# Epsilon add of the layer-norm inverse deviation on the Pool engine: operand form, constant set-up and semaphore waits

A Trainium2 kernel in raw Bass, reviewed for correctness before it was run.

## The reference

~~~python
import numpy as np
import jax
import jax.numpy as jnp
def _softmax(x, axis=-1):
    return jax.nn.softmax(x, axis=axis)
def _gelu(x):
    return jax.nn.gelu(x, approximate=True)
def _silu(x):
    return jax.nn.silu(x)
def _sigmoid(x):
    return jax.nn.sigmoid(x)
def _layernorm(x, axis=-1, eps=1e-05):
    m = jnp.mean(x, axis=axis, keepdims=True)
    v = jnp.var(x, axis=axis, keepdims=True)
    return (x - m) / jnp.sqrt(v + eps)
def _scatter_add(tgt, idx, src, axis=0):
    return tgt.at[idx].add(src)
def _segment_sum(src, seg, n):
    return jax.ops.segment_sum(src, seg, n)
kernel_name = 'mk_adj_preln_d2_adj_r2_2b9f6e'
def setup_inputs(seed: int=0):
    np.random.seed(seed)
    _w = jnp.asarray
    def _rec_inputs():
        import jax
        import jax.numpy as jnp
        _gk = jax.random.key(seed)
        x = -0.0005963 + 1.001 * jax.random.normal(jax.random.fold_in(_gk, 1), (3327, 256), jnp.float32)
        _a = jax.random.bernoulli(jax.random.fold_in(_gk, 2), 0.00480914, (3327, 3327))
        _a = jnp.logical_or(_a, jnp.swapaxes(_a, -1, -2))
        _a = jnp.logical_or(_a, jnp.eye(3327, dtype=bool))
        _af = _a.astype(jnp.float32)
        adj = _af
        return (x, adj)
    x, adj = _rec_inputs()
    def _L0_gnn_setup():
        import jax, jax.numpy as jnp
        import numpy as np
        N = 3072
        D_IN = 256
        D_OUT = 256
        DENSITY = 0.005
        key = jax.random.key(seed)
        ks = jax.random.split(key, 12)
        x = jax.random.normal(ks[0], (N, D_IN), dtype=jnp.float32)
        adj_a = (jax.random.uniform(ks[1], (N, N)) < DENSITY).astype(jnp.float32)
        adj_b = (jax.random.uniform(ks[2], (N, N)) < DENSITY).astype(jnp.float32)
        W_sa = jax.random.normal(ks[3], (D_IN, D_OUT), dtype=jnp.float32) * (1.414 / np.sqrt(D_IN + D_OUT))
        a_sa = jax.random.normal(ks[4], (1, 2 * D_OUT), dtype=jnp.float32) * (1.414 / np.sqrt(1 + 2 * D_OUT))
        stdv = 1.0 / np.sqrt(D_OUT)
        W_gcnb = jax.random.uniform(ks[5], (D_IN, D_OUT), minval=-stdv, maxval=stdv, dtype=jnp.float32)
        b_gcnb = jax.random.uniform(ks[6], (D_OUT,), minval=-stdv, maxval=stdv, dtype=jnp.float32)
        s = 1.0 / np.sqrt(2 * D_IN)
        Wa = jax.random.uniform(ks[7], (1, 2 * D_IN), minval=-s, maxval=s, dtype=jnp.float32)
        ba = jax.random.uniform(ks[8], (1,), minval=-s, maxval=s, dtype=jnp.float32)
        Wb = jax.random.uniform(ks[9], (1, 2 * D_IN), minval=-s, maxval=s, dtype=jnp.float32)
        bb = jax.random.uniform(ks[10], (1,), minval=-s, maxval=s, dtype=jnp.float32)
        return {'x': x, 'adj_a': adj_a, 'adj_b': adj_b, 'W_sa': W_sa, 'a_sa': a_sa, 'W_gcnb': W_gcnb, 'b_gcnb': b_gcnb, 'Wa': Wa, 'ba': ba, 'Wb': Wb, 'bb': bb}
    _L0_gnn_all = _L0_gnn_setup()
    _L0_gnn_in = {k: v for k, v in _L0_gnn_all.items() if k in ('W_sa', 'a_sa', 'W_gcnb', 'b_gcnb', 'Wa', 'ba', 'Wb', 'bb')}
    del _L0_gnn_all
    def _L1_gnn_setup():
        import jax, jax.numpy as jnp
        import numpy as np
        N = 8192
        D_IN = 256
        D_OUT = 256
        AVG_DEG = 32.0
        key = jax.random.key(seed)
        k1, k2, k3, k4 = jax.random.split(key, 4)
        p = AVG_DEG / N
        adjacency = (jax.random.uniform(k1, (N, N)) < p).astype(jnp.float32)
        adjacency = jnp.maximum(adjacency, adjacency.T)
        node_degree = jnp.sum(adjacency, axis=1, keepdims=True) + 1.0
        x = jax.random.normal(k2, (N, D_IN), dtype=jnp.float32)
        W = jax.random.normal(k3, (D_IN, D_OUT), dtype=jnp.float32) * (1.0 / np.sqrt(D_IN))
        b = jax.random.normal(k4, (D_OUT,), dtype=jnp.float32) * 0.01
        return {'x': x, 'adjacency': adjacency, 'node_degree': node_degree, 'W': W, 'b': b}
    _L1_gnn_all = _L1_gnn_setup()
    _L1_gnn_in = {k: v for k, v in _L1_gnn_all.items() if k in ('W', 'b')}
    del _L1_gnn_all
    return {'x': x, 'adj': adj, 'L0_gnn_W_sa': _L0_gnn_in['W_sa'], 'L0_gnn_a_sa': _L0_gnn_in['a_sa'], 'L0_gnn_W_gcnb': _L0_gnn_in['W_gcnb'], 'L0_gnn_b_gcnb': _L0_gnn_in['b_gcnb'], 'L0_gnn_Wa': _L0_gnn_in['Wa'], 'L0_gnn_ba': _L0_gnn_in['ba'], 'L0_gnn_Wb': _L0_gnn_in['Wb'], 'L0_gnn_bb': _L0_gnn_in['bb'], 'L1_gnn_W': _L1_gnn_in['W'], 'L1_gnn_b': _L1_gnn_in['b']}
def reference(x, adj, L0_gnn_W_sa, L0_gnn_a_sa, L0_gnn_W_gcnb, L0_gnn_b_gcnb, L0_gnn_Wa, L0_gnn_ba, L0_gnn_Wb, L0_gnn_bb, L1_gnn_W, L1_gnn_b):
    import jax
    import jax.numpy as jnp
    def _L0_gnn_ref(x, adj_a, adj_b, W_sa, a_sa, W_gcnb, b_gcnb, Wa, ba, Wb, bb):
        import jax, jax.numpy as jnp
        import numpy as np
        N = 3072
        D_IN = 256
        D_OUT = 256
        DENSITY = 0.005
        type_sum_a = adj_a @ x
        type_sum_b = adj_b @ x
        attn_a = jax.nn.sigmoid(jnp.concatenate([type_sum_a, x], axis=1) @ Wa.T + ba)
        attn_b = jax.nn.sigmoid(jnp.concatenate([type_sum_b, x], axis=1) @ Wb.T + bb)
        h = x @ W_sa
        Hd = h.shape[1]
        s_left = h @ a_sa[0, :Hd]
        s_right = h @ a_sa[0, Hd:]
        scores = s_left[:, None] + s_right[None, :]
        e = jnp.where(adj_a != 0, jnp.exp(-jax.nn.leaky_relu(scores, 0.01)), 0.0)
        attn = e / (jnp.sum(e, axis=1, keepdims=True) + 1e-05)
        x_a = attn @ h
        x_b = adj_b @ (x @ W_gcnb) + b_gcnb
        return jax.nn.sigmoid(attn_a * x_a + attn_b * x_b)
    def _L1_gnn_ref(x, adjacency, node_degree, W, b):
        import jax, jax.numpy as jnp
        import numpy as np
        N = 8192
        D_IN = 256
        D_OUT = 256
        AVG_DEG = 32.0
        n = adjacency.shape[0]
        a_hat = adjacency + jnp.eye(n, dtype=adjacency.dtype)
        dinv = jax.lax.rsqrt(node_degree)
        a_norm = dinv * a_hat * dinv
        pooled = a_norm @ x + x
        return jax.nn.relu(pooled @ W + b)
    deg = jnp.maximum((adj != 0).astype(jnp.float32).sum(-1), 1.0)
    h = jnp.maximum(_layernorm(x, axis=-1), 0.0)
    x = x + _L0_gnn_ref(h, adj, adj, L0_gnn_W_sa, L0_gnn_a_sa, L0_gnn_W_gcnb, L0_gnn_b_gcnb, L0_gnn_Wa, L0_gnn_ba, L0_gnn_Wb, L0_gnn_bb)
    h = jnp.maximum(_layernorm(x, axis=-1), 0.0)
    x = x + _L1_gnn_ref(h, adj, deg[..., None], L1_gnn_W, L1_gnn_b)
    return x
_drawn_inputs = setup_inputs
def setup_inputs(seed=0):
    import zlib
    import numpy as np
    out = dict(_drawn_inputs(seed))
    spreads = {}
    factors = {'L0_gnn_W_sa': 29.143,
     'L0_gnn_a_sa': 60.307,
     'L0_gnn_b_gcnb': 52.572,
     'L0_gnn_Wa': 4.933,
     'L1_gnn_b': 8.0}
    for name, (base, spread) in spreads.items():
        noise = np.random.default_rng([zlib.crc32(name.encode()), seed]).standard_normal(out[name].shape)
        drawn = base * np.exp(spread * noise) if base else spread * noise
        out[name] = jnp.asarray(drawn.astype(out[name].dtype))
    for name, factor in factors.items():
        out[name] = (out[name] * factor).astype(out[name].dtype)
    return out
~~~

## The kernel before

This version passed the check below.

~~~python
from contextlib import ExitStack
import concourse.bass as bass
from concourse import mybir
F32 = mybir.dt.float32
F16 = mybir.dt.float16
BF16 = mybir.dt.bfloat16
U32 = mybir.dt.uint32
ALU = mybir.AluOpType
ACT = mybir.ActivationFunctionType
P = 128
QUAD = 32
LN_EPS = 1e-5
SUM_EPS = 1e-5
SLOPE = 0.01
def gnn_kernel(nc, x, adj, W_sa, a_sa, W_g, b_g, Wa, ba, Wb, bb, W1, b1, out):
    N, D = x.shape
    PAIRS = -(-N // (2 * P))
    TILES = 2 * PAIRS
    QN = TILES * QUAD
    HALVES = D // P
    HW = D + 2
    ones_col = D
    GROUPS = [(0, 4), (4, 8), (8, PAIRS)]
    AGROUPS = [(0, 4), (4, 8), (8, PAIRS)]
    with ExitStack() as ctx:
        def sb(name, shape, dt=F32):
            return ctx.enter_context(nc.sbuf_tensor(name, shape, dt))
        def ps(name):
            return ctx.enter_context(nc.psum_tensor(name, [P, 512], F32))
        def sem(name):
            return ctx.enter_context(nc.semaphore(name))
        adjT_store = nc.dram_tensor("adjT_store", [PAIRS, P, PAIRS * 256], U32, kind="Internal").ap()
        xs = sb("xs", [P, TILES, D])
        h1 = [sb(f"h1_{l}", [P, TILES, HW], F16) for l in range(2)]
        h2 = [sb(f"h2_{l}", [P, TILES, D], F16) for l in range(2)]
        stage = sb("stage", [P, 2, 4, QN], BF16)
        adjT = sb("adjT", [P, PAIRS, 2, P, 2], BF16)
        Z = sb("Z", [P, PAIRS, 2, 2 * P])
        E2 = sb("E2", [P, PAIRS, 2, 2 * P], BF16)
        sl = sb("sl", [P, TILES * P])
        slp = sb("slp", [P, 2 * P])
        srw = sb("srw", [P, TILES, 4])
        sr99 = sb("sr99", [P, TILES])
        vr = sb("vr", [P, TILES])
        el = sb("el", [P, TILES])
        mv = sb("mv", [P, 2, 2, 2])
        bst = sb("bst", [P, 2, 2, 6])
        ve = sb("ve", [P, 2, 2])
        rstd = sb("rstd", [P, 2, 2])
        nmr = sb("nmr", [P, 2, 2])
        mhalf = sb("mhalf", [P, 2])
        hf = sb("hf", [P, 2, 2, D])
        hT = sb("hT", [P, 2, HALVES, 2 * P])
        ident = sb("ident", [P, P])
        wsa = sb("wsa", [P, HALVES, D])
        wg = sb("wg", [P, HALVES, HW])
        w1 = sb("w1", [P, HALVES, D])
        w4 = sb("w4", [P, HALVES, 4])
        wlrep = sb("wlrep", [P, HALVES, P])
        ones = sb("ones", [P, P])
        arep = sb("arep", [P, 2 * D])
        prod = sb("prod", [P, D])
        bias4 = sb("bias4", [P, 2, 4])
        bgrep = sb("bgrep", [P, D])
        b1rep = sb("b1rep", [P, D])
        Th = sb("Th", [P, 2, HW])
        AE = sb("AE", [P, 2, D])
        TTa = sb("TTa", [P, 2, HALVES, P])
        TTe = sb("TTe", [P, 2, HALVES, P])
        degm = sb("degm", [P, 2])
        dr = sb("dr", [P, TILES])
        drp = sb("drp", [P, 2])
        ssum = sb("ssum", [P, 2])
        rs = sb("rs", [P, 2])
        zg = sb("zg", [P, 2, 2])
        eg = sb("eg", [P, 2, 2])
        eg1 = sb("eg1", [P, 2, 2])
        gate = sb("gate", [P, 2, 2])
        ub = sb("ub", [P, 2, D])
        wm = sb("wm", [P, 2, D])
        wx = sb("wx", [P, 2, D])
        hp = sb("hp", [P, 2, D])
        osb = sb("osb", [P, 2, D])
        accE = [ps("accE0"), ps("accE1")]
        accA = [ps("accA0"), ps("accA1")]
        tp = ps("tp")
        dB = [ps("dB0"), ps("dB1")]
        dA = ps("dA")
        x_in = [sem(f"x_in{g}") for g in range(len(GROUPS))]
        w_in = sem("w_in")
        pads = sem("pads")
        consts = sem("consts")
        id0 = sem("id0")
        wprep = sem("wprep")
        wchain = sem("wchain")
        stats = [sem(f"stats_{l}") for l in range(2)]
        bnr = [sem(f"bnr_{l}") for l in range(2)]
        vplus = [sem(f"vplus_{l}") for l in range(2)]
        rstd_ok = [sem(f"rstd_ok_{l}") for l in range(2)]
        nmr_ok = [sem(f"nmr_ok_{l}") for l in range(2)]
        hf_ok = [sem(f"hf_ok_{l}") for l in range(2)]
        h1_ok = [sem(f"h1_ok_{l}") for l in range(2)]
        h2_ok = sem("h2_ok")
        hT_ps = sem("hT_ps")
        hT_ok = sem("hT_ok")
        proj = sem("proj")
        srw_ok = sem("srw_ok")
        sl_ok = sem("sl_ok")
        adj_in = sem("adj_in")
        tr_done = sem("tr_done")
        stored = sem("stored")
        a_done = sem("a_done")
        slp_ok = sem("slp_ok")
        vr_ok = sem("vr_ok")
        sr99_ok = sem("sr99_ok")
        pl_ok = sem("pl_ok")
        exp_ok = sem("exp_ok")
        mask_ok = sem("mask_ok")
        e2_ok = sem("e2_ok")
        unit_done = sem("unit_done")
        th_ok = sem("th_ok")
        deg_c = sem("deg_c")
        deg_ok = sem("deg_ok")
        tp_w = sem("tp_w")
        tp_ev = sem("tp_ev")
        db_ok = sem("db_ok")
        da_ok = sem("da_ok")
        rs_c = sem("rs_c")
        rs_ok = sem("rs_ok")
        ae_ok = sem("ae_ok")
        zg_ok = sem("zg_ok")
        eg_ok = sem("eg_ok")
        gate_c = sem("gate_c")
        gate_ok = sem("gate_ok")
        ub_ok = sem("ub_ok")
        wm_c = sem("wm_c")
        wm_ok = sem("wm_ok")
        wx_ok = sem("wx_ok")
        x1_c = sem("x1_c")
        x1_ok = sem("x1_ok")
        adj_ld = [sem(f"adj_ld{g}") for g in range(len(AGROUPS))]
        grp_done = [sem(f"grp_done{g}") for g in range(len(AGROUPS))]
        hp_ok = sem("hp_ok")
        pt_c = sem("pt_c")
        pool_ok = sem("pool_ok")
        drp_ok = sem("drp_ok")
        l1t_w = sem("l1t_w")
        l1t_ev = sem("l1t_ev")
        l1d_ok = sem("l1d_ok")
        ob_c = sem("ob_c")
        o_ok = sem("o_ok")
        o_out = sem("o_out")
        N_WDMA = 14
        block = ctx.enter_context(nc.Block())
        @block.sync
        def _(sp):
            sp.wait_ge(pads, 2)
            for g, (u0, u1) in enumerate(GROUPS):
                for b in range(4):
                    full = u1 if (b < 3 or u1 < PAIRS) else PAIRS - 1
                    src = bass.AP(x.tensor, (QN * b + 64 * u0) * D,
                                  [[2 * D, QUAD], [64 * D, full - u0], [1, 2 * D]])
                    dst = xs[32 * b:32 * b + 32, 2 * u0:2 * full, :].rearrange("p (u v) d -> p u (v d)", v=2)
                    sp.dma_start(dst, src).then_inc(x_in[g], 16)
                    if full < u1:
                        r0 = QN * b + 64 * full
                        src = bass.AP(x.tensor, r0 * D, [[2 * D, QUAD - 1], [1, 2 * D]])
                        dst = xs[96:96 + QUAD - 1, 2 * full:2 * u1, :].rearrange("p v d -> p (v d)")
                        sp.dma_start(dst, src).then_inc(x_in[g], 16)
                        src = bass.AP(x.tensor, (N - 1) * D, [[D, 1], [1, D]])
                        sp.dma_start(xs[P - 1:P, 2 * full, :], src).then_inc(x_in[g], 16)
            with sp.Fori(0, PAIRS) as q:
                sp.wait_ge(tr_done, q + 1)
                sp.dma_start(adjT_store[bass.ds(q, 1)].rearrange("a p n -> p (a n)"),
                             adjT[:].rearrange("p u e i v -> p (u e i v)").bitcast(U32)).then_inc(stored, 16)
            sp.wait_ge(stored, 16 * PAIRS)
            def load_pair(q):
                for g, (u0, u1) in enumerate(AGROUPS):
                    yield g, (adjT[:, u0:u1].rearrange("p u e i v -> p (u e i v)").bitcast(U32),
                              adjT_store[bass.ds(q, 1), :, 256 * u0:256 * u1].rearrange("a p n -> p (a n)"))
            sp.wait_ge(mask_ok, PAIRS * PAIRS)
            sp.wait_ge(a_done, TILES)
            for g, (dst, src) in load_pair(0):
                sp.dma_start(dst, src).then_inc(adj_ld[g], 16)
            with sp.Fori(0, PAIRS - 1) as q:
                for g, (dst, src) in load_pair(q + 1):
                    sp.wait_ge(grp_done[g], q + 1)
                    sp.dma_start(dst, src).then_inc(adj_ld[g], 16)
        @block.gpsimd
        def _(pool):
            pool.memset(ident[:], 0.0).then_inc(id0, 1)
            pool.memset(ones[:], 1.0).then_inc(consts, 1)
            pool.memset(mhalf[:], -0.5).then_inc(consts, 1)
            for l in range(2):
                pool.memset(h1[l][:, :, ones_col:HW], 1.0).then_inc(consts, 1)
            pool.wait_ge(id0, 1)
            pool.affine_select(out=ident[:], in_=ident[:], compare_op=ALU.not_equal, fill=1.0, base=0,
                               pattern=[[-1, P]], channel_multiplier=1).then_inc(consts, 1)
            def load_adj(q, last=False):
                n = 0
                for b in range(4):
                    w = QN if b < 3 else QN - 1
                    for e in range(2):
                        short = last and e == 1
                        base = q * (64 * N) + (e * N + QN * b)
                        dst = stage[32 * b:32 * b + 32, e]
                        src = bass.AP(adj.tensor, base, [[2 * N, QUAD], [QN * N, 3 if short else 4], [1, w]])
                        pool.dma_start(dst[:, 0:3 if short else 4, 0:w], src).then_inc(adj_in, 16)
                        n += 1
                        if short:
                            src = bass.AP(adj.tensor, base + 3 * QN * N, [[2 * N, QUAD - 1], [1, w]])
                            pool.dma_start(dst[0:QUAD - 1, 3, 0:w], src).then_inc(adj_in, 16)
                            n += 1
                return n
            def inv_std(i, par, l):
                if l:
                    pool.wait_ge(nmr_ok[0], PAIRS)
                pool.wait_ge(stats[l], i + 1)
                pool.tensor_scalar(ve[:, par], mv[:, par, :, 1], LN_EPS, None, ALU.add).then_inc(vplus[l], 1)
                pool.wait_ge(vplus[l], i + 1)
                if l:
                    pool.wait_ge(h2_ok, PAIRS + i)
                elif i >= 2:
                    pool.wait_ge(hf_ok[0], 2 * (i - 1))
                pool.tensor_tensor(rstd[:, par], ve[:, par], mhalf[:], ALU.pow).then_inc(rstd_ok[l], 1)
            def first_part(i, par, l, dst):
                pool.wait_ge(hf_ok[l], 2 * i + 2)
                pool.tensor_copy(dst, hf[:, par]).then_inc(h1_ok[l], 1)
            def later_h(q):
                inv_std(q, 0, 1)
                first_part(q, 0, 1, h1[1][:, bass.ds(2 * q, 2), 0:D])
            pool.wait_ge(pads, 1)
            load_adj(0)
            for i in range(PAIRS + 2):
                if i < PAIRS:
                    inv_std(i, i % 2, 0)
                if i >= 2:
                    first_part(i - 2, i % 2, 0, h1[0][:, 2 * (i - 2):2 * (i - 1), 0:D])
            pool.wait_ge(tr_done, 1)
            load_adj(1)
            with pool.Fori(0, PAIRS - 3) as q:
                pool.wait_ge(tr_done, q + 2)
                load_adj(q + 2)
                later_h(q)
            pool.wait_ge(tr_done, PAIRS - 1)
            pool.memset(stage[:, 1, 3, :], 0.0).then_inc(pads, 1)
            pool.wait_ge(pads, 3)
            load_adj(PAIRS - 1, last=True)
            later_h(PAIRS - 3)
            later_h(PAIRS - 2)
            later_h(PAIRS - 1)
            def self_h(q):
                pool.tensor_tensor(hp[:], h1[1][:, bass.ds(2 * q, 2), 0:D], h2[1][:, bass.ds(2 * q, 2), :],
                                   ALU.add).then_inc(hp_ok, 1)
            pool.wait_ge(h2_ok, 2 * PAIRS)
            self_h(0)
            with pool.Fori(0, PAIRS - 1) as q:
                pool.wait_ge(pool_ok, 2 * q + 2)
                self_h(q + 1)
        @block.scalar
        def _(act):
            def wdma(dst, src, scattered=False):
                act.dma_start(dst, src, allow_slow_non_contiguous=scattered).then_inc(w_in, 16)
            rep = lambda t, off, n: bass.AP(t.tensor, off, [[0, P], [1, n]])
            wdma(wsa[:], W_sa.rearrange("(h p) o -> p h o", p=P))
            wdma(arep[:], rep(a_sa, 0, 2 * D))
            for k, w in enumerate((Wa, Wb)):
                wdma(w4[:, :, 1 + k], w[0, D:2 * D].rearrange("(h p) -> p h", p=P), True)
                wdma(wg[:, :, D + k], w[0, 0:D].rearrange("(h p) -> p h", p=P), True)
            wdma(wg[:, :, 0:D], W_g.rearrange("(h p) o -> p h o", p=P))
            wdma(bgrep[:], rep(b_g, 0, D))
            for e in range(2):
                wdma(bias4[:, e, 1:2], rep(ba, 0, 1))
                wdma(bias4[:, e, 2:3], rep(bb, 0, 1))
            wdma(w1[:], W1.rearrange("(h p) o -> p h o", p=P))
            wdma(b1rep[:], rep(b1, 0, D))
            def norm(i, par, l, src):
                if l:
                    act.wait_ge(hT_ps, PAIRS)
                act.wait_ge(nmr_ok[l], i + 1)
                for e in range(2):
                    act.activation(hf[:, par, e], src[:, e], ACT.Relu, bias=nmr[:, par, e:e + 1],
                                   scale=rstd[:, par, e:e + 1]).then_inc(hf_ok[l], 1)
            for i in range(PAIRS + 2):
                if i < PAIRS:
                    act.wait_ge(x_in[[g for g, (a, b) in enumerate(GROUPS) if a <= i < b][0]],
                                16 * (4 if i < GROUPS[-1][0] else 6))
                    if i >= 2:
                        act.wait_ge(h2_ok, i - 1)
                        act.wait_ge(hT_ps, i - 1)
                    norm(i, i % 2, 0, xs[:, 2 * i:2 * i + 2])
                j = i - 1
                if 0 <= j < PAIRS:
                    act.wait_ge(hT_ps, j + 1)
                    if j >= 2:
                        act.wait_ge(proj, 2 * (j - 1))
                    act.activation(hT[:, j % 2], [tp, dA][j % 2][:].rearrange("p (h n) -> p h n", h=HALVES),
                                   ACT.Copy).then_inc(hT_ok, 1)
                j = i - 2
                if 0 <= j < PAIRS:
                    act.wait_ge(proj, 2 * j + 2)
                    act.activation(sl[:, 2 * P * j:2 * P * (j + 1)], dB[j % 2][:, 0:2 * P],
                                   ACT.Copy).then_inc(sl_ok, 1)
            act.wait_ge(sl_ok, PAIRS)
            act.wait_ge(srw_ok, PAIRS)
            act.activation(vr[:], srw[:, :, 0], ACT.Exp, scale=-SLOPE).then_inc(vr_ok, 1)
            act.activation(el[:], srw[:, :, 3], ACT.Exp, scale=SLOPE).then_inc(vr_ok, 1)
            act.wait_ge(sr99_ok, 1)
            def leaky(m, u, fresh):
                if not fresh:
                    act.wait_ge(unit_done, (m - 1) * PAIRS + (u + 1))
                for v in range(2):
                    t = 2 * u + v
                    ins = act.activation(Z[:, u, v], slp[:], ACT.Relu, bias=sr99[:, t:t + 1], scale=1.0 - SLOPE)
                ins.then_inc(pl_ok, 1)
            def expo(m, u):
                act.wait_ge(pl_ok, m * PAIRS + (u + 1))
                act.activation(Z[:, u], Z[:, u], ACT.Exp, scale=-1.0).then_inc(exp_ok, 1)
            def sums_out(m):
                for e in range(2):
                    act.wait_ge(a_done, 2 * m + (e + 1))
                    if e == 0:
                        act.wait_ge(deg_ok, m)
                        act.wait_ge(tp_w, 2 * m)
                    act.activation(Th[:, e, 0:D + 1], accA[e][:, 0:D + 1], ACT.Copy).then_inc(th_ok, 1)
            def turned_a(m):
                act.wait_ge(tp_w, 2 * m + 1)
                act.wait_ge(db_ok, m)
                act.activation(TTa[:].rearrange("p e h i -> p (e h i)"), tp[:], ACT.Copy).then_inc(tp_ev, 1)
            def attn_out(q):
                act.wait_ge(rs_ok, q + 1)
                for e in range(2):
                    act.activation(AE[:, e], accE[e][:, 0:D], ACT.Copy, scale=rs[:, e:e + 1]).then_inc(ae_ok, 1)
            def turned_e(q):
                act.wait_ge(tp_w, 2 * q + 2)
                act.activation(TTe[:].rearrange("p e h i -> p (e h i)"), tp[:], ACT.Copy).then_inc(tp_ev, 1)
            def gate_exp(q):
                act.wait_ge(zg_ok, q + 1)
                act.activation(eg[:], zg[:], ACT.Exp, scale=-1.0).then_inc(eg_ok, 1)
            def gated_b(q):
                act.wait_ge(gate_ok, q + 1)
                act.wait_ge(db_ok, q + 1)
                for e in range(2):
                    act.activation(ub[:, e], dB[e][:, 0:D], ACT.Copy, scale=gate[:, e, 1:2]).then_inc(ub_ok, 1)
            def sigm_exp(q):
                act.wait_ge(wm_ok, 2 * q + 2)
                act.activation(wx[:], wm[:], ACT.Exp, scale=-1.0).then_inc(wx_ok, 1)
            def norm_later(q):
                act.wait_ge(x1_ok, q + 1)
                act.wait_ge(h2_ok, PAIRS + q)
                norm(q, 0, 1, xs[:, bass.ds(2 * q, 2)])
            def layer0(m, q):
                act.activation(slp[:], sl[:, bass.ds(m * (2 * P), 2 * P)], ACT.Copy).then_inc(slp_ok, 1)
                act.wait_ge(slp_ok, m + 1)
                for u in range(PAIRS + 1):
                    if u < PAIRS:
                        leaky(m, u, q is None)
                    if u >= 1:
                        expo(m, u - 1)
                    if q is not None:
                        if u == 1:
                            attn_out(q)
                        if u == 2:
                            gate_exp(q)
                        if u == 4:
                            turned_e(q)
                        if u == 5:
                            gated_b(q)
                        if u == 8:
                            sigm_exp(q)
                        if u == 11:
                            norm_later(q)
                    if u == 9:
                        sums_out(m)
                    if u == 12:
                        turned_a(m)
            layer0(0, None)
            with act.Fori(0, PAIRS - 1) as q:
                layer0(q + 1, q)
            last = PAIRS - 1
            attn_out(last)
            gate_exp(last)
            turned_e(last)
            gated_b(last)
            sigm_exp(last)
            norm_later(last)
            def turned_p(q):
                act.wait_ge(l1t_w, q + 1)
                act.activation(TTa[:].rearrange("p e h i -> p (e h i)"), tp[:], ACT.Copy).then_inc(l1t_ev, 1)
            def store_out(q, rows=QUAD):
                for b in range(4):
                    k = rows if b == 3 else QUAD
                    dst = bass.AP(out.tensor, (QN * b) * D + q * (64 * D), [[2 * D, k], [1, 2 * D]])
                    act.dma_start(dst, osb[32 * b:32 * b + k].rearrange("p e d -> p (e d)")).then_inc(o_out, 16)
            turned_p(0)
            with act.Fori(0, PAIRS - 1) as q:
                act.wait_ge(o_ok, q + 1)
                store_out(q)
                turned_p(q + 1)
            act.wait_ge(o_ok, PAIRS)
            store_out(PAIRS - 1, QUAD - 1)
            dst = bass.AP(out.tensor, (N - 1) * D, [[D, 1], [1, D]])
            act.dma_start(dst, osb[P - 1:P, 0, :]).then_inc(o_out, 16)
            act.wait_ge(o_out, 64 * PAIRS + 16)
        @block.tensor
        def _(pe):
            def transposes(dst, src):
                for e in range(2):
                    for h in range(HALVES):
                        ins = pe.transpose(dst[:, (e * HALVES + h) * P:(e * HALVES + h + 1) * P],
                                           src[:, e, h * P:(h + 1) * P], ident[:])
                return ins
            def adj_tile(u, v, e, l, first, last):
                w = adjT[:, u, e, :, v]
                t = 2 * u + v
                pe.matmul(accA[e][:, 0:D + 1], w, h1[l][:, t, 0:D + 1], start=first, stop=False)
                return pe.matmul(accA[e][:, 0:D], w, h2[l][:, t, :], start=False, stop=last)
            pe.wait_ge(consts, 5)
            for i in range(PAIRS + 3):
                if i < PAIRS:
                    pe.wait_ge(hf_ok[0], 2 * i + 2)
                    if i >= 2:
                        pe.wait_ge(hT_ok, i - 1)
                    dst = [tp, dA][i % 2]
                    for h in range(HALVES):
                        for e in range(2):
                            ins = pe.transpose(dst[:, (2 * h + e) * P:(2 * h + e + 1) * P],
                                               hf[:, i % 2, e, h * P:(h + 1) * P], ident[:])
                    ins.then_inc(hT_ps, 1)
                j = i - 1
                if 0 <= j < PAIRS:
                    if j == 0:
                        pe.wait_ge(wprep, 1)
                    pe.wait_ge(hT_ok, j + 1)
                    if j >= 2:
                        pe.wait_ge(srw_ok, j - 1)
                        pe.wait_ge(sl_ok, j - 1)
                    for e in range(2):
                        for h in range(HALVES):
                            ins = pe.matmul(accE[j % 2][:, 4 * e:4 * e + 4], hT[:, j % 2, h, e * P:(e + 1) * P],
                                            w4[:, h, :], start=(h == 0), stop=(h == HALVES - 1))
                    ins.then_inc(proj, 1)
                    for h in range(HALVES):
                        ins = pe.matmul(dB[j % 2][:, 0:2 * P], wlrep[:, h, :], hT[:, j % 2, h, :],
                                        start=(h == 0), stop=(h == HALVES - 1))
                    ins.then_inc(proj, 1)
                j = i - 3
                if 0 <= j < PAIRS:
                    if j == 0:
                        pe.wait_ge(tr_done, 1)
                    pe.wait_ge(h1_ok[0], j + 1)
                    pe.wait_ge(h2_ok, j + 1)
                    for v in range(2):
                        for e in range(2):
                            last = j == PAIRS - 1 and v == 1
                            ins = adj_tile(j, v, e, 0, j == 0 and v == 0, last)
                            if last:
                                ins.then_inc(a_done, 1)
            def adj_part(m, e):
                if e == 0:
                    pe.wait_ge(tr_done, m + 1)
                pe.wait_ge(th_ok, 2 * m + (e - 1))
                for u in range(PAIRS):
                    for v in range(2):
                        t = 2 * u + v
                        ins = adj_tile(u, v, e, 0, t == 0, t == TILES - 1)
                ins.then_inc(a_done, 1)
            def unit(m, u):
                pe.wait_ge(e2_ok, m * PAIRS + (u + 1))
                for v in range(2):
                    t = 2 * u + v
                    for e in range(2):
                        zhi = Z[:, u, v, e * P:(e + 1) * P].bitcast(BF16).rearrange("p (i w) -> p i w", w=2)[:, :, 1]
                        zlo = E2[:, u, v, e * P:(e + 1) * P]
                        pe.matmul(accE[e][:, 0:D + 1], zhi, h1[0][:, t, 0:D + 1], start=(t == 0), stop=False)
                        pe.matmul(accE[e][:, 0:D], zhi, h2[0][:, t, :], start=False, stop=False)
                        ins = pe.matmul(accE[e][:, 0:D + 1], zlo, h1[0][:, t, 0:D + 1], start=False,
                                        stop=(t == TILES - 1))
                ins.then_inc(unit_done, 1)
            def turn_a(m):
                pe.wait_ge(th_ok, 2 * m + 2)
                pe.wait_ge(tp_ev, 2 * m)
                transposes(tp, Th).then_inc(tp_w, 1)
            def dense_b(m):
                pe.wait_ge(tp_ev, 2 * m + 1)
                pe.wait_ge(ub_ok, 2 * m)
                for e in range(2):
                    for h in range(HALVES):
                        ins = pe.matmul(dB[e][:, 0:HW], TTa[:, e, h, :], wg[:, h, :], start=(h == 0),
                                        stop=(h == HALVES - 1))
                ins.then_inc(db_ok, 1)
            def turn_e(q):
                pe.wait_ge(ae_ok, 2 * q + 2)
                pe.wait_ge(tp_ev, 2 * q + 1)
                transposes(tp, AE).then_inc(tp_w, 1)
            def dense_a(q):
                pe.wait_ge(tp_ev, 2 * q + 2)
                pe.wait_ge(h2_ok, PAIRS + q)
                for e in range(2):
                    for h in range(HALVES):
                        ins = pe.matmul(dA[:, e * D:(e + 1) * D], TTe[:, e, h, :], wsa[:, h, :],
                                        start=(h == 0), stop=(h == HALVES - 1))
                ins.then_inc(da_ok, 1)
            def layer0(m, q):
                if q is not None:
                    adj_part(m, 0)
                    turn_e(q)
                    adj_part(m, 1)
                    dense_a(q)
                for u in range(PAIRS):
                    unit(m, u)
                    if u == 9:
                        turn_a(m)
                dense_b(m)
            pe.wait_ge(w_in, 16 * N_WDMA)
            pe.wait_ge(srw_ok, PAIRS)
            pe.wait_ge(sl_ok, PAIRS)
            layer0(0, None)
            with pe.Fori(0, PAIRS - 1) as q:
                layer0(q + 1, q)
            turn_e(PAIRS - 1)
            dense_a(PAIRS - 1)
            def group(m, g):
                pe.wait_ge(adj_ld[g], 16 * m + 16)
                u0, u1 = AGROUPS[g]
                pe.wait_ge(h2_ok, PAIRS + u1)
                pe.wait_ge(h1_ok[1], u1)
                for u in range(u0, u1):
                    for v in range(2):
                        for e in range(2):
                            t = 2 * u + v
                            ins = adj_tile(u, v, e, 1, t == 0, t == TILES - 1)
                ins.then_inc(grp_done[g], 1)
            def turn_p(q):
                pe.wait_ge(pool_ok, 2 * q + 2)
                transposes(tp, AE).then_inc(l1t_w, 1)
            def dense_p(q):
                pe.wait_ge(l1t_ev, q + 1)
                for e in range(2):
                    for h in range(HALVES):
                        ins = pe.matmul(dA[:, e * D:(e + 1) * D], TTa[:, e, h, :], w1[:, h, :],
                                        start=(h == 0), stop=(h == HALVES - 1))
                ins.then_inc(l1d_ok, 1)
            pe.wait_ge(th_ok, TILES)
            for g in range(3):
                group(0, g)
            def layer1(q, first=False):
                pe.wait_ge(pool_ok, 2 * q + 2)
                group(q + 1, 0)
                turn_p(q)
                group(q + 1, 1)
                group(q + 1, 2)
                if not first:
                    pe.wait_ge(o_ok, q)
                dense_p(q)
            layer1(0, True)
            with pe.Fori(1, PAIRS - 1) as q:
                layer1(q)
            turn_p(PAIRS - 1)
            pe.wait_ge(o_ok, PAIRS - 1)
            dense_p(PAIRS - 1)
        @block.vector
        def _(dve):
            dve.memset(stage[96:P, :, :, QN - 1:QN], 0.0).then_inc(pads, 1)
            dve.memset(xs[96:P, TILES - 1, :], 0.0).then_inc(pads, 1)
            dve.memset(bias4[:, :, 0:1], 0.0)
            dve.memset(bias4[:, :, 3:4], 0.0).then_inc(wchain, 1)
            def pair_stats(i, par, l, src):
                if l:
                    dve.wait_ge(nmr_ok[0], PAIRS)
                    dve.wait_ge(x1_ok, i + 1)
                for e in range(2):
                    ins = dve.bn_stats(bst[:, par, e], src[:, e])
                ins.then_inc(bnr[l], 1)
                if l:
                    dve.wait_ge(nmr_ok[0], PAIRS)
                dve.wait_ge(bnr[l], i + 1)
                for e in range(2):
                    ins = dve.bn_aggr(mv[:, par, e], bst[:, par, e])
                ins.then_inc(stats[l], 1)
            def pair_nmr(i, par, l):
                dve.wait_ge(rstd_ok[l], i + 1)
                dve.scalar_tensor_tensor(out=nmr[:, par], in0=mv[:, par, :, 0], scalar=-1.0, in1=rstd[:, par],
                                         op0=ALU.mult, op1=ALU.mult).then_inc(nmr_ok[l], 1)
            def second_part(i, par, l, first, dst):
                dve.wait_ge(h1_ok[l], i + 1)
                dve.tensor_tensor(dst, hf[:, par], first, ALU.subtract).then_inc(h2_ok, 1)
            def turn_adj():
                for e in range(2):
                    src = stage[:, e].bitcast(U32).rearrange("p b (u r) -> p b u r", r=QUAD)
                    dst = adjT[:, :, e].rearrange("p u (b c) v -> p b u (c v)", b=4).bitcast(U32)
                    ins = dve.transpose(dst, src)
                ins.then_inc(tr_done, 1)
            def weights():
                dve.wait_ge(w_in, 16 * N_WDMA)
                n = 1
                for h in range(HALVES):
                    for k, dst in enumerate((w4[:, h, 3:4], w4[:, h, 0:1])):
                        dve.tensor_tensor_reduce(out=prod[:], in0=wsa[:, h, :], in1=arep[:, k * D:(k + 1) * D],
                                                 scale=1.0, scalar=0.0, op0=ALU.mult, op1=ALU.add,
                                                 accum_out=dst).then_inc(wchain, 1)
                        n += 1
                        dve.wait_ge(wchain, n)
                dve.wait_ge(consts, 5)
                for h in range(HALVES):
                    ins = dve.tensor_scalar(wlrep[:, h, :], ones[:], w4[:, h, 3:4], None, ALU.mult)
                ins.then_inc(wprep, 1)
            for i in range(PAIRS + 4):
                if i < PAIRS:
                    g = [g for g, (a, b) in enumerate(GROUPS) if a <= i < b][0]
                    dve.wait_ge(x_in[g], 16 * (4 if g < len(GROUPS) - 1 else 6))
                    if i >= 2:
                        dve.wait_ge(nmr_ok[0], i - 1)
                    pair_stats(i, i % 2, 0, xs[:, 2 * i:2 * i + 2])
                if i == 0:
                    weights()
                j = i - 1
                if 0 <= j < PAIRS:
                    if j >= 2:
                        dve.wait_ge(hf_ok[0], 2 * (j - 1))
                    pair_nmr(j, j % 2, 0)
                j = i - 2
                if 0 <= j < PAIRS:
                    second_part(j, j % 2, 0, h1[0][:, 2 * j:2 * j + 2, 0:D], h2[0][:, 2 * j:2 * j + 2])
                if i == 2:
                    dve.wait_ge(adj_in, 16 * 8)
                    turn_adj()
                j = i - 4
                if 0 <= j < PAIRS:
                    dve.wait_ge(proj, 2 * j + 1)
                    dve.tensor_tensor(srw[:, 2 * j:2 * j + 2, :],
                                      accE[j % 2][:, 0:8].rearrange("p (e k) -> p e k", k=4), bias4[:],
                                      ALU.add).then_inc(srw_ok, 1)
            dve.wait_ge(srw_ok, PAIRS)
            dve.tensor_scalar(sr99[:], srw[:, :, 0], 1.0 - SLOPE, None, ALU.mult).then_inc(sr99_ok, 1)
            dve.wait_ge(vr_ok, 2)
            def mask(m, u):
                dve.wait_ge(exp_ok, m * PAIRS + (u + 1))
                for v in range(2):
                    t = 2 * u + v
                    ins = dve.scalar_tensor_tensor(out=Z[:, u, v], in0=adjT[:, u, :, :, v].rearrange("p e i -> p (e i)"),
                                                   scalar=vr[:, t:t + 1], in1=Z[:, u, v], op0=ALU.mult, op1=ALU.mult)
                ins.then_inc(mask_ok, 1)
            def split(m, u):
                dve.wait_ge(mask_ok, m * PAIRS + (u + 1))
                hi = Z[:, u].bitcast(BF16).rearrange("p v (i w) -> p v i w", w=2)[:, :, :, 1]
                dve.tensor_tensor(E2[:, u], Z[:, u], hi, ALU.subtract).then_inc(e2_ok, 1)
            def degrees(m):
                dve.wait_ge(th_ok, 2 * m + 2)
                dve.tensor_scalar(degm[:], Th[:, :, ones_col], 1.0, None, ALU.max).then_inc(deg_c, 1)
                dve.wait_ge(deg_c, m + 1)
                dve.reciprocal(dr[:, bass.ds(2 * m, 2)], degm[:]).then_inc(deg_ok, 1)
            def row_sums(q):
                dve.wait_ge(unit_done, q * PAIRS + PAIRS)
                for e in range(2):
                    ins = dve.scalar_tensor_tensor(out=ssum[:, e:e + 1], in0=el[:, bass.ds(2 * q + e, 1)],
                                                   scalar=SUM_EPS, in1=accE[e][:, ones_col:ones_col + 1],
                                                   op0=ALU.mult, op1=ALU.add)
                ins.then_inc(rs_c, 1)
                dve.wait_ge(rs_c, q + 1)
                dve.reciprocal(rs[:], ssum[:]).then_inc(rs_ok, 1)
            def gate_args(q):
                dve.wait_ge(db_ok, q + 1)
                for e in range(2):
                    ins = dve.tensor_tensor(zg[:, e:e + 1], dB[e][:, D:HW].rearrange("p (a k) -> p a k", a=1),
                                            srw[:, bass.ds(2 * q + e, 1), 1:3], ALU.add)
                ins.then_inc(zg_ok, 1)
            def gates(q):
                dve.wait_ge(eg_ok, q + 1)
                dve.tensor_scalar(eg1[:], eg[:], 1.0, None, ALU.add).then_inc(gate_c, 1)
                dve.wait_ge(gate_c, q + 1)
                dve.reciprocal(gate[:], eg1[:]).then_inc(gate_ok, 1)
            def mix(q):
                dve.wait_ge(ub_ok, 2 * q + 2)
                dve.wait_ge(da_ok, q + 1)
                for e in range(2):
                    dve.scalar_tensor_tensor(out=wm[:, e], in0=bgrep[:], scalar=gate[:, e, 1:2], in1=ub[:, e],
                                             op0=ALU.mult, op1=ALU.add).then_inc(wm_c, 1)
                for e in range(2):
                    dve.wait_ge(wm_c, 2 * q + (e + 1))
                    dve.scalar_tensor_tensor(out=wm[:, e], in0=dA[:, e * D:(e + 1) * D],
                                             scalar=gate[:, e, 0:1], in1=wm[:, e], op0=ALU.mult,
                                             op1=ALU.add).then_inc(wm_ok, 1)
            def residual(q):
                dve.wait_ge(h2_ok, PAIRS + q)
                dve.wait_ge(wx_ok, q + 1)
                dve.tensor_scalar(wm[:], wx[:], 1.0, None, ALU.add).then_inc(x1_c, 1)
                dve.wait_ge(x1_c, 2 * q + 1)
                dve.reciprocal(wx[:], wm[:]).then_inc(x1_c, 1)
                dve.wait_ge(x1_c, 2 * q + 2)
                dve.tensor_tensor(xs[:, bass.ds(2 * q, 2)], xs[:, bass.ds(2 * q, 2)], wx[:],
                                  ALU.add).then_inc(x1_ok, 1)
                pair_stats(q, 0, 1, xs[:, bass.ds(2 * q, 2)])
            def later_second(q):
                second_part(q, 0, 1, h1[1][:, bass.ds(2 * q, 2), 0:D], h2[1][:, bass.ds(2 * q, 2)])
            def layer0(m, q, adj_count):
                if q is not None:
                    dve.wait_ge(adj_in, adj_count)
                    dve.wait_ge(a_done, 2 * m)
                    dve.wait_ge(stored, 16 * m)
                    dve.wait_ge(mask_ok, m * PAIRS)
                    turn_adj()
                    row_sums(q)
                for u in range(PAIRS + 1):
                    if u < PAIRS:
                        mask(m, u)
                    if u >= 1:
                        split(m, u - 1)
                    if q is not None:
                        if u == 0:
                            gate_args(q)
                        if u == 2:
                            gates(q)
                        if u == 6:
                            mix(q)
                        if u == 8:
                            residual(q)
                        if u == 10:
                            pair_nmr(q, 0, 1)
                        if u == 12:
                            later_second(q)
                    if u == 11:
                        degrees(m)
            layer0(0, None, 0)
            with dve.Fori(0, PAIRS - 2) as q:
                layer0(q + 1, q, q * 128 + 256)
            layer0(PAIRS - 1, PAIRS - 2, 128 * PAIRS + 64)
            last = PAIRS - 1
            row_sums(last)
            gate_args(last)
            gates(last)
            mix(last)
            residual(last)
            pair_nmr(last, 0, 1)
            later_second(last)
            def pooled(m):
                dve.wait_ge(grp_done[-1], m + 1)
                dve.wait_ge(hp_ok, m + 1)
                dve.tensor_copy(drp[:], dr[:, bass.ds(2 * m, 2)]).then_inc(drp_ok, 1)
                for e in range(2):
                    dve.tensor_tensor(wm[:, e], accA[e][:, 0:D], hp[:, e], ALU.add).then_inc(pt_c, 1)
                dve.wait_ge(drp_ok, m + 1)
                for e in range(2):
                    dve.wait_ge(pt_c, 2 * m + (e + 1))
                    dve.scalar_tensor_tensor(out=AE[:, e], in0=wm[:, e], scalar=drp[:, e:e + 1], in1=hp[:, e],
                                             op0=ALU.mult, op1=ALU.add).then_inc(pool_ok, 1)
            def output(q, first=False):
                dve.wait_ge(l1d_ok, q + 1)
                dve.tensor_tensor(wx[:], dA[:].rearrange("p (e d) -> p e d", e=2),
                                  bass.AP(b1rep[:].tensor, 0, [[D, P], [0, 2], [1, D]]), ALU.add).then_inc(ob_c, 1)
                dve.wait_ge(ob_c, q + 1)
                if not first:
                    dve.wait_ge(o_out, 64 * q)
                dve.scalar_tensor_tensor(out=osb[:], in0=wx[:], scalar=0.0, in1=xs[:, bass.ds(2 * q, 2)],
                                         op0=ALU.max, op1=ALU.add).then_inc(o_ok, 1)
            pooled(0)
            dve.wait_ge(l1t_w, 1)
            pooled(1)
            output(0, True)
            with dve.Fori(1, PAIRS - 1) as q:
                dve.wait_ge(l1t_w, q + 1)
                pooled(q + 1)
                output(q)
            output(PAIRS - 1)
_INS = ['x', 'adj', 'L0_gnn_W_sa', 'L0_gnn_a_sa', 'L0_gnn_W_gcnb', 'L0_gnn_b_gcnb', 'L0_gnn_Wa', 'L0_gnn_ba',
        'L0_gnn_Wb', 'L0_gnn_bb', 'L1_gnn_W', 'L1_gnn_b']
def kernel(**inputs):
    import numpy as _np
    import concourse.bacc as _bacc
    from concourse import mybir as _mybir
    from concourse.bass_utils import run_bass_kernel_spmd as _run
    nc = _bacc.Bacc("TRN2", target_bir_lowering=False, num_devices=1)
    arrays, args = {}, []
    for name in _INS:
        a = _np.ascontiguousarray(inputs[name])
        arrays[f"in_{name}_dram"] = a
        args.append(nc.dram_tensor(f"in_{name}_dram", a.shape, _mybir.dt.from_np(a.dtype), kind="ExternalInput").ap())
    shape = inputs['x'].shape
    args.append(nc.dram_tensor("out_0_dram", shape, _mybir.dt.float32, kind="ExternalOutput").ap())
    gnn_kernel(nc, *args)
    r = _run(nc, [arrays], core_ids=[0])
    return r.results[0]["out_0_dram"]
~~~

## The change

The change turns the Pool engine's `mv + LN_EPS` from a `tensor_scalar` with an immediate into a `tensor_tensor` add against a constant tile `lneps`, the same instruction kind as the power step after it. The tile is filled once with the other constants, and the `consts` totals awaited by PE and DVE rise from 5 to 6. It also drops the layer-1 wait on `nmr_ok[0]` in `inv_std`, because the `stats[1]` wait already carries that order.

~~~diff
--- before.py
+++ after.py
@@ -48,8 +48,9 @@
         ve = sb("ve", [P, 2, 2])
         rstd = sb("rstd", [P, 2, 2])
         nmr = sb("nmr", [P, 2, 2])
         mhalf = sb("mhalf", [P, 2])
+        lneps = sb("lneps", [P, 2])
         hf = sb("hf", [P, 2, 2, D])
         hT = sb("hT", [P, 2, HALVES, 2 * P])
         ident = sb("ident", [P, P])
         wsa = sb("wsa", [P, HALVES, D])
@@ -190,8 +191,9 @@
         def _(pool):
             pool.memset(ident[:], 0.0).then_inc(id0, 1)
             pool.memset(ones[:], 1.0).then_inc(consts, 1)
             pool.memset(mhalf[:], -0.5).then_inc(consts, 1)
+            pool.memset(lneps[:], LN_EPS).then_inc(consts, 1)
             for l in range(2):
                 pool.memset(h1[l][:, :, ones_col:HW], 1.0).then_inc(consts, 1)
             pool.wait_ge(id0, 1)
             pool.affine_select(out=ident[:], in_=ident[:], compare_op=ALU.not_equal, fill=1.0, base=0,
@@ -212,12 +214,10 @@
                             pool.dma_start(dst[0:QUAD - 1, 3, 0:w], src).then_inc(adj_in, 16)
                             n += 1
                 return n
             def inv_std(i, par, l):
-                if l:
-                    pool.wait_ge(nmr_ok[0], PAIRS)
                 pool.wait_ge(stats[l], i + 1)
-                pool.tensor_scalar(ve[:, par], mv[:, par, :, 1], LN_EPS, None, ALU.add).then_inc(vplus[l], 1)
+                pool.tensor_tensor(ve[:, par], mv[:, par, :, 1], lneps[:], ALU.add).then_inc(vplus[l], 1)
                 pool.wait_ge(vplus[l], i + 1)
                 if l:
                     pool.wait_ge(h2_ok, PAIRS + i)
                 elif i >= 2:
@@ -414,9 +414,9 @@
                 w = adjT[:, u, e, :, v]
                 t = 2 * u + v
                 pe.matmul(accA[e][:, 0:D + 1], w, h1[l][:, t, 0:D + 1], start=first, stop=False)
                 return pe.matmul(accA[e][:, 0:D], w, h2[l][:, t, :], start=False, stop=last)
-            pe.wait_ge(consts, 5)
+            pe.wait_ge(consts, 6)
             for i in range(PAIRS + 3):
                 if i < PAIRS:
                     pe.wait_ge(hf_ok[0], 2 * i + 2)
                     if i >= 2:
@@ -600,9 +600,9 @@
                                                  scale=1.0, scalar=0.0, op0=ALU.mult, op1=ALU.add,
                                                  accum_out=dst).then_inc(wchain, 1)
                         n += 1
                         dve.wait_ge(wchain, n)
-                dve.wait_ge(consts, 5)
+                dve.wait_ge(consts, 6)
                 for h in range(HALVES):
                     ins = dve.tensor_scalar(wlrep[:, h, :], ones[:], w4[:, h, 3:4], None, ALU.mult)
                 ins.then_inc(wprep, 1)
             for i in range(PAIRS + 4):
~~~

## The check

The check is the build for the chip, then a run in the instruction-level simulator with its race detector on. The run must end, and the outputs must be finite and agree with the reference within bounds. The ways it can end:

A. it passes
B. a data race: two accesses to the same memory (SBUF, PSUM or DRAM) that nothing orders, a PSUM bank conflict among them
C. a semaphore race: a wait that different increments can meet, or an increment or clear that is not ordered with a wait and can change what the wait sees
D. deadlock or hang: instructions wait on each other for ever, whether the build finds the cycle, the simulator stops, or the run times out
E. NaN or inf turns up in an output or on the way
F. wrong values: finite, but they differ from the reference by more than the check allows
G. a read of memory that was never written or still holds another tile's data, or an access out of bounds
H. the build refuses the kernel: no space, an operand or instruction that the hardware rules do not allow, or a check of the builder such as low-precision accumulation
I. the chip stops the program with an error

## The review, before the run

With N = 3327 and D = 256, PAIRS = 13, TILES = 26 and QN = 832.

**Removed wait, `pool.wait_ge(nmr_ok[0], PAIRS)`.** It guarded the first layer-1 write of `ve[:, 0]` against the Pool power step of layer-0 pair 12, which reads `ve[:, 0]`.
- Before `later_h(0)`, Pool has run `first_part(12)`, which waits `hf_ok[0] >= 26`.
- ACT makes that increment after `nmr_ok[0] >= 13`, and DVE's `pair_nmr(12)` waited `rstd_ok[0] >= 13`. The old read is therefore complete.
- `stats[1] >= 1` gives the same order, since layer-1 `pair_stats` still waits `nmr_ok[0]`.
- For q >= 1, `first_part(q-1)` waits `hf_ok[1] >= 2q`, which follows `rstd_ok[1] >= q`. Safe.

**`rstd` and `mv`.** The `rstd` overwrite keeps `h2_ok >= PAIRS + i` in layer 1 and `hf_ok[0]` in layer 0. The `mv` read is still behind `stats[l] >= i + 1`. Safe.

**`consts` counts.** The increments are `ones`, `mhalf`, `lneps`, two `h1` column fills and the `affine_select`, which makes 6. PE and DVE both wait for 6, so no increment is missing and none can stand in for another. Safe.

**`lneps`, the new buffer.** Its writer is `pool.memset(lneps[:], LN_EPS).then_inc(consts, 1)`. Its reader is `pool.tensor_tensor(ve[:, par], mv[:, par, :, 1], lneps[:], ALU.add)`, also on Pool. Pool never waits on `consts`; only PE and DVE do. At trip i = 0 the waits that Pool has passed before this read are:
- `id0 >= 1`, raised by the `ident` memset. That is issued before the `lneps` memset and says nothing about it.
- `pads >= 1`, raised by a DVE memset.
- `stats[0] >= 1`, raised by DVE's `bn_aggr` for pair 0. Its chain is DVE memsets, `pads >= 2` on SP, the x DMAs, `x_in[0] >= 64`, `bn_stats`, `bn_aggr`. DVE's own `consts` wait sits in `weights()`, called after `pair_stats(0, ...)`, so this chain holds no Pool work.

No semaphore edge runs from the `lneps` memset to its first read. Only Pool program order stands between them.

The neighbouring constant `mhalf` does not have this gap. Its first read is after `pool.wait_ge(vplus[l], i + 1)`, and `vplus` is raised by a Pool instruction issued after the `mhalf` memset. The old `tensor_scalar` read no Pool-written tile, so the step before `vplus` needed nothing. From trip 1 on, the `vplus` wait of trip 0 covers `lneps` too. The exposed access is the first add alone.

Does same-engine order count? The rest of the code acts as if it does not:
- Pool waits `id0` between the `ident` memset and the `affine_select`, and `vplus` between the add and the power step.
- DVE waits `wchain` after each `tensor_tensor_reduce`, although successive trips clash only on the scratch `prod`.
- `bnr`, `mask_ok`, `pt_c`, `drp_ok` and `ob_c` all guard DVE against itself.

The Trainium skill's GPSIMD Engine Reference says completion gates only what waits on the instruction's semaphore and does not hold back the next Pool instruction. Its measured stale case is a read across cores. Here each core reads its own partitions, and the memset is tiny and early, so the value would probably be right on silicon. A happens-before detector would still see a write and a read that nothing orders.

**Shapes, dtypes, space.** `mv[:, par, :, 1]`, `lneps[:]` and `ve[:, par]` are all [128, 2] fp32. `lneps` costs 8 bytes per partition on roughly 202,000 in use, under about 208 KiB. No PSUM operand reaches Pool. Safe.

**Numerics.** The same fp32 1e-5 is added, so results are unchanged.

**Deadlock.** One wait was removed and two totals were raised to a count that is reached. No cycle appears.

**Least trusted place:** the first `inv_std(0, 0, 0)` add reading `lneps`. The main route to a pass is a detector that accepts Pool program order.

Chances: A 29%, B 64%, C 2%, D 1%, E 1%, F 1%, G 1%, H 1%, I 0%.

Forecast: B

## The result

The version failed with a data race.

~~~text
RaceCondition: Single-core race (core 0)
READ(lneps) without proper synchronization with prior op WRITE(lneps) which is Pool instruction #8, but this READ is only synchronized with Pool instructions through #5.
Prior Instruction I-120 :  PL Memset out=[dt.float32@lneps_set:[[2, 128], [1, 2]]] mode=Const constant=925353388  update:S[consts]++1
Current Instruction I-137 :  PL TensorTensor wait:S[stats_0]>=1 out=[dt.float32@ve_set:[[4, 128], [1, 2]]] in=[dt.float32@mv_set+1:[[8, 128], [2, 2]], dt.float32@lneps_set:[[2, 128], [1, 2]]] op=AluOpType.add  update:S[vplus_0]++1
~~~

## The repair

A later version passed the same check. Against the failing version:

~~~diff
--- before.py
+++ after.py
@@ -231,6 +231,7 @@
                 first_part(q, 0, 1, h1[1][:, bass.ds(2 * q, 2), 0:D])
             pool.wait_ge(pads, 1)
             load_adj(0)
+            pool.wait_ge(consts, 6)
             for i in range(PAIRS + 2):
                 if i < PAIRS:
                     inv_std(i, i % 2, 0)
~~~

## Why

The change replaces an immediate with a tile. The old `pool.tensor_scalar(ve[:, par], mv[:, par, :, 1], LN_EPS, None, ALU.add)` read only `mv`, which DVE writes and which the `stats[l]` wait covers. The new `pool.tensor_tensor(ve[:, par], mv[:, par, :, 1], lneps[:], ALU.add)` also reads `lneps`, which Pool itself writes with `pool.memset(lneps[:], LN_EPS).then_inc(consts, 1)`. Nothing on Pool waits for that memset before the first add.

The two instructions in the message can be identified. The constant 925353388 is the bit pattern of fp32 1e-5, so I-120 is the `lneps` memset. I-137 carries `wait:S[stats_0]>=1` and writes `ve_set` at offset 0, so it is the add of `inv_std(0, 0, 0)`, trip i = 0 of layer 0.

The bound "through #5" also fits the code. The memsets stand in the order `ident`, `ones`, `mhalf`, `lneps`. If `lneps` is Pool instruction #8 and the numbers are consecutive, `ident` is #5. The only Pool increment that Pool has waited for by then is `pool.wait_ge(id0, 1)`, which the `ident` memset raises.

The other waits bring no newer Pool work. `pool.wait_ge(pads, 1)` is met by a DVE memset. `stats[0] >= 1` comes from DVE's `bn_aggr`. Before it stand the DVE memsets, the x loads on SP and `bn_stats`. DVE's own `dve.wait_ge(consts, 6)` sits in `weights()`, which is called after `pair_stats(0, ...)`, so it comes too late to order the first add.

The totals of 6 order `lneps` before later PE and DVE work. Neither engine reads `lneps`; its only reader is Pool.

The power step reads `mhalf`, also a Pool memset, and the version before the change passed with it. There `vplus[l]`, raised by a Pool instruction issued after the memset, stands between the two. The add has no such step in front of it on trip 0.

The repair is one line, `pool.wait_ge(consts, 6)`, placed after `load_adj(0)` and before the loop. `consts` has exactly six increments: `ones`, `mhalf`, `lneps`, two `h1` column fills and the `affine_select`. The value 6 is therefore reached only when all six have completed, the `lneps` memset among them.

That is a real completion edge from the write to the read, so it cures the missing order and does not merely silence the report. It cannot block for ever: all six increments come from Pool instructions earlier in Pool's own code, and their only inner wait is `id0`. A wait for a smaller count was not run.

The repair leaves the rest of the change alone. The dropped `pool.wait_ge(nmr_ok[0], PAIRS)` and the totals of 6 on PE and DVE are still there in the version that passed, so neither caused the failure.

The printed report names one race, so it says nothing directly about later trips. From trip 1 on the `vplus` wait of trip 0 would cover `lneps`, as it covers `mhalf`; a repair that ordered only the first add was not run. Returning to the immediate form would also remove the read of `lneps`. That exact mix, without the `nmr_ok[0]` wait, was not run.

## On a chip

Harm on a chip is unlikely but not excluded. The Trainium skill's GPSIMD Engine Reference says that each Q7 core starts its share of the next instruction after finishing its share of the last, and its measured stale read is of partitions that a different core wrote, while by the code both `lneps` instructions cover the same partitions on the same cores. No chip run is shown, and the page does not promise that a core's own earlier write has landed without a semaphore wait.

## The review in hindsight

The review named both the cause and the letter. The deciding step was listing every wait Pool had passed before the first add and asking which instruction raises each: "No semaphore edge runs from the `lneps` memset to its first read. Only Pool program order stands between them." The tool's "through #5" agrees with its remark that `id0` is raised by the `ident` memset, issued before `lneps`.

It also followed the `stats[0]` chain back through DVE and saw that the `consts` wait in `weights()` comes after `pair_stats(0, ...)`. Without that step the new total of 6 on DVE could have passed for cover.

Its comparison with `mhalf` explained why the same kind of constant was safe one step later. It left open whether program order on one engine counts, and read the answer from the kernel's own self-waits such as `id0` and `vplus`; the run confirmed that reading. Its clearing of the removed `nmr_ok[0]` wait is borne out by the repaired version, which passed without it. No real flaw shows.

## What to carry to other kernels

When an immediate becomes a constant tile, the instruction gains a read, and that read needs a wait that covers the fill, or an explicit drain, even when the same engine does both. List the waits the reader has passed before its first use and find which instruction raises each one; a wait raised by an earlier instruction, or by another engine's unrelated work, does not cover the fill. Raising a shared total for other engines does not protect the engine that reads the tile, unless before the read it waits for something that one of them issued after its own wait for that total. Where several fills share one semaphore, check that the awaited count cannot be reached before the fill in question has completed.
